# A change to a kernel

A Trainium2 kernel in Tile for eight cores. Each change is traced through the code before it is run; then its result is given, and at the end why.

## The reference

~~~python
import numpy as np
import jax
import jax.numpy as jnp
def _softmax(x, axis=-1):
    return jax.nn.softmax(x, axis=axis)
def _gelu(x):
    return jax.nn.gelu(x, approximate=True)
def _silu(x):
    return jax.nn.silu(x)
def _sigmoid(x):
    return jax.nn.sigmoid(x)
def _layernorm(x, axis=-1, eps=1e-05):
    m = jnp.mean(x, axis=axis, keepdims=True)
    v = jnp.var(x, axis=axis, keepdims=True)
    return (x - m) / jnp.sqrt(v + eps)
def _scatter_add(tgt, idx, src, axis=0):
    return tgt.at[idx].add(src)
def _segment_sum(src, seg, n):
    return jax.ops.segment_sum(src, seg, n)
kernel_name = 'mk_adj_preln_d1_adj_r2_d2340b'
def setup_float32(seed: int=0):
    np.random.seed(seed)
    _w = jnp.asarray
    def _rec_inputs():
        import jax
        import jax.numpy as jnp
        _gk = jax.random.key(0)
        x = -0.0005207 + 1.001 * jax.random.normal(jax.random.fold_in(_gk, 1), (8192, 128), jnp.float32)
        _a = jax.random.bernoulli(jax.random.fold_in(_gk, 2), 0.000244141, (8192, 8192))
        _a = jnp.logical_or(_a, jnp.swapaxes(_a, -1, -2))
        _a = jnp.logical_or(_a, jnp.eye(8192, dtype=bool))
        _af = _a.astype(jnp.float32)
        _af = _af * jax.random.uniform(jax.random.fold_in(_gk, 3), (8192, 8192), jnp.float32, 0.05, 1)
        adj = _af
        return (x, adj)
    x, adj = _rec_inputs()
    def _L0_gnn_setup():
        import jax, jax.numpy as jnp
        import numpy as np
        N = 4096
        D_IN = 128
        D_OUT = 128
        key = jax.random.key(0)
        k1, k2, k3 = jax.random.split(key, 3)
        x = jax.random.normal(k1, (N, D_IN), dtype=jnp.float32)
        adj = jax.random.uniform(k2, (N, N), dtype=jnp.float32)
        W = jax.random.normal(k3, (D_OUT, D_IN), dtype=jnp.float32) * (1.0 / np.sqrt(D_IN))
        return {'x': x, 'adj': adj, 'W': W}
    _L0_gnn_all = _L0_gnn_setup()
    _L0_gnn_in = {k: v for k, v in _L0_gnn_all.items() if k in ('W',)}
    del _L0_gnn_all
    return {'x': x, 'adj': adj, 'L0_gnn_W': _L0_gnn_in['W']}
def reference_float32(x, adj, L0_gnn_W):
    import jax
    import jax.numpy as jnp
    def _L0_gnn_ref(x, adj, W):
        import jax, jax.numpy as jnp
        import numpy as np
        N = 4096
        D_IN = 128
        D_OUT = 128
        A_hat = adj + jnp.eye(adj.shape[0], dtype=adj.dtype)
        d_inv_sqrt = jnp.sum(A_hat, axis=1) ** (-0.5)
        A_norm = d_inv_sqrt[:, None] * A_hat * d_inv_sqrt[None, :]
        support = x @ W.T
        out = A_norm @ support
        return jax.nn.relu(out)
    h = jnp.maximum(_layernorm(x, axis=-1), 0.0)
    x = x + _L0_gnn_ref(h, adj, L0_gnn_W)
    return x
_drawn_inputs = setup_float32
def setup_float32(seed=0):
    import zlib
    import numpy as np
    out = dict(_drawn_inputs(seed))
    spreads = {}
    factors = {}
    for name, (base, spread) in spreads.items():
        noise = np.random.default_rng([zlib.crc32(name.encode()), seed]).standard_normal(out[name].shape)
        drawn = base * np.exp(spread * noise) if base else spread * noise
        out[name] = jnp.asarray(drawn.astype(out[name].dtype))
    for name, factor in factors.items():
        out[name] = (out[name] * factor).astype(out[name].dtype)
    return out
def setup_inputs():
    return {k: jnp.asarray(v).astype(jnp.bfloat16) for k, v in setup_float32(0).items()}
def reference(**inputs):
    out = reference_float32(**{k: v.astype(jnp.float32) for k, v in inputs.items()})
    return jax.tree.map(lambda v: v.astype(jnp.bfloat16), out)
~~~

## The kernel

This version passes the check below.

~~~python
import concourse.bass as bass
from concourse import mybir
from concourse.libnrt import CoreAddress, get_dma_mask_from_physical, logical_to_physical_core_id
from concourse.masks import make_identity
F32 = mybir.dt.float32
BF = mybir.dt.bfloat16
U32 = mybir.dt.uint32
ACTF = mybir.ActivationFunctionType
ALU = mybir.AluOpType
ENG = mybir.EngineType
N = 8192
D = 128
R = 8
ROWS = N // R
NT = ROWS // 32
CA = [1152] * 2 + [1408] * 2 + [1536] * 14 + [1408] * 12 + [960, 704]
EARLY = 18
F = 4
PIECES = [(0, 0, 128), (1, 0, 128), (2, 0, 128), (3, 0, 64), (3, 64, 128)]
EDGES = [0, 256, 512, 768, 896, 1024]
EPS = 1e-5
UNITS = [2] * 9 + [1] * 14
BUDGET = 1550.0
SLOTS = 9
DEPTH = 6
def input_shard_spec():
    s = ("core_a", "core_b", "hbm")
    return {"x": (s, None), "adj": (s, None)}
def kernel(tc, ins, outs):
    nc = tc.nc
    x, adj, w = ins["x"], ins["adj"], ins["L0_gnn_W"]
    out = outs[0]
    ne = len(UNITS)
    starts = [sum(UNITS[:e]) for e in range(ne)]
    unit_of = [e for e in range(ne) for _ in range(UNITS[e])]
    with (
        tc.sbuf_pool(name="big", bufs=1) as big,
        tc.psum_pool(name="ps", bufs=1) as ps,
    ):
        at = big.tile([128, NT, ROWS], U32, name="at")
        h_all = big.tile([128, NT, 2, D], BF, name="h_all")
        xin = [big.tile([128, 5, 2048], BF, name="xin0"), big.tile([128, 4, 2048], BF, name="xin1")]
        gath = xin[1][:].rearrange("p t x -> p (t x)").rearrange("p (r f z) -> p r f z", r=R, f=F)
        d_sq = [big.tile([128, UNITS[e], 2], F32, name=f"d_sq{e}") for e in range(ne)]
        d_out = [big.tile([128, UNITS[e], 2], F32, name=f"d_out{e}") for e in range(ne)]
        zt = [big.tile([128, 4, D], BF, name=f"zt{k}") for k in range(4)]
        ident = big.tile([128, 128], F32, name="ident")
        identb = big.tile([128, 128], BF, name="identb")
        sel = big.tile([128, 32], BF, name="sel")
        sel2 = big.tile([128, 2, 128], BF, name="sel2")
        zero = big.tile([128, 512], BF, name="zero")
        xp = big.tile([128, 8, D], BF, name="xp")
        xn = big.tile([128, F, 2 * D], BF, name="xn")
        hs = big.tile([128, 8, D], BF, name="hs")
        st = big.tile([128, 8, 6], F32, name="st")
        mv = big.tile([128, 8, 2], F32, name="mv")
        rs = big.tile([128, 8], F32, name="rs")
        nb = big.tile([128, 8], F32, name="nb")
        wsb = big.tile([128, D], BF, name="wsb")
        wt = big.tile([128, D], BF, name="wt")
        pa = big.tile([128, NT], F32, name="pa")
        pt = big.tile([128, NT], BF, name="pt")
        pd = big.tile([128, NT], F32, name="pd")
        junk_a = big.tile([128, max(CA)], BF, name="junk_a")
        junk_d = big.tile([128, 1024], BF, name="junk_d")
        d32 = big.tile([16, 2, 32], F32, name="d32")
        tmp = big.tile([128, D], BF, name="tmp")
        xs = big.tile([128, D], BF, name="xs")
        d_nat = big.tile([128, F, 2], F32, name="d_nat")
        oT = junk_a[:, 0:ROWS]
        o_sb = gath[:, 0]
        acc = [ps.tile([128, 512], F32, name=f"acc{k}") for k in range(5)]
        y0, ca, cb = [ps.tile([128, 512], F32, name=f"y{k}") for k in range(3)]
        y = [y0, ca, cb, acc[0], acc[1], acc[2]]
        with (
            tc.collective(
                replica_groups=[list(range(R))],
                shared_outs=[h_all[:], gath],
                sems=ne + 2 * len(PIECES),
            ) as cc,
            tc.manual_schedule(),
        ):
            make_identity(nc, ident[:])
            xv = x.rearrange("(g c a e) d -> c g a (e d)", g=8, c=4, a=16)
            def load_x(c, eng):
                eng.dma_start(xp[:, 2 * c : 2 * c + 2, :].rearrange("p e d -> p (e d)"), xv[c])
            def load_half(t, h):
                nc.sync.dma_start(
                    xin[0][64 * h : 64 * h + 64, t, :],
                    adj[32 * t : 32 * t + 32, 4096 * h : 4096 * h + 4096].rearrange("b (q x) -> q b x", q=2),
                )
            load_x(0, nc.scalar)
            load_x(2, nc.scalar)
            load_half(0, 0)
            load_x(1, nc.sync)
            load_half(0, 1)
            load_x(3, nc.sync)
            load_half(1, 0)
            load_half(1, 1)
            nc.vector.memset(zero[:], 0.0)
            def slots(t, n):
                k = t % SLOTS
                return xin[0][:, k : k + n, :] if k < 5 else xin[1][:, k - 5 : k - 5 + n, :]
            def slot(t):
                return slots(t, 1)[:, 0, :]
            loads = []
            def load(t0, n):
                xt = slots(t0, n)
                for q in range(4):
                    d = nc.sync.dma_start(
                        xt[32 * q : 32 * q + 32],
                        adj[32 * t0 : 32 * t0 + 32 * n, 2048 * q : 2048 * q + 2048].rearrange(
                            "(t b) x -> b t x", b=32
                        ),
                    )
                    if len(loads) >= DEPTH:
                        tc.add_manual_dep(
                            d.ins,
                            loads[-DEPTH],
                            mybir.DependencyInfo(mybir.DependencyClass.Sync, mybir.DependencyReason.DATA),
                            reason="bounds the queue the broadcasts share",
                        )
                    loads.append(d.ins.name)
            def sums_a(t, ca):
                nc.scalar.activation(
                    out=junk_a[:, 0:ca], in_=slot(t)[:, 0:ca], func=ACTF.Copy, accum_out=pa[:, t : t + 1]
                )
            def sums_d(t, ca):
                v = slot(t)
                n = (2048 - ca) // 2
                nc.vector.scalar_tensor_tensor(
                    out=junk_d[:, 0:n],
                    in0=v[:, ca : ca + n],
                    scalar=1.0,
                    in1=v[:, ca + n : 2048],
                    op0=ALU.mult,
                    op1=ALU.add,
                    accum_out=pd[:, t : t + 1],
                )
            def flip(t):
                nc.vector.transpose(
                    out=at[:, :, 32 * t : 32 * t + 32],
                    in_=slot(t).bitcast(U32).rearrange("p (s c a) -> p c s a", s=2, a=16),
                )
            def layernorm():
                for k in range(8):
                    nc.vector.bn_stats(out=st[:, k, :], in_=xp[:, k, :])
                for k in range(8):
                    nc.vector.bn_aggr(out=mv[:, k, :], in_=st[:, k, :])
                nc.vector.tensor_scalar(
                    out=rs[:], in0=mv[:, :, 1], scalar1=EPS, scalar2=None, op0=ALU.add
                )
                nc.scalar.activation(out=rs[:], in_=rs[:], func=ACTF.Sqrt)
                nc.vector.reciprocal(out=rs[:], in_=rs[:])
                nc.vector.scalar_tensor_tensor(
                    out=nb[:], in0=mv[:, :, 0], scalar=-1.0, in1=rs[:], op0=ALU.mult, op1=ALU.mult
                )
                for k in range(4):
                    nc.scalar.activation(
                        out=hs[:, k, :], in_=xp[:, k, :], func=ACTF.Relu, scale=rs[:, k : k + 1], bias=nb[:, k : k + 1]
                    )
                for k in range(4, 8):
                    nc.gpsimd.tensor_scalar(
                        out=hs[:, k, :],
                        in0=xp[:, k, :],
                        scalar1=rs[:, k : k + 1],
                        scalar2=nb[:, k : k + 1],
                        op0=ALU.mult,
                        op1=ALU.add,
                    )
                nc.gpsimd.tensor_scalar(out=hs[:, 4:8, :], in0=hs[:, 4:8, :], scalar1=0.0, scalar2=None, op0=ALU.max)
            rowsum_ps = {}
            def rows(e):
                lo = 32 * (starts[e] // 8)
                return slice(lo, lo + 32)
            def total(e, eng):
                s = slice(starts[e], starts[e] + UNITS[e])
                eng.tensor_tensor(out=pt[:, s], in0=pa[:, s], in1=pd[:, s], op=ALU.add)
            def combine(e):
                p = (ca, cb)[e % 2][:, 0 : 2 * UNITS[e]].rearrange("p (t e) -> p t e", e=2)
                s = slice(starts[e], starts[e] + UNITS[e])
                for par in range(2):
                    nc.tensor.matmul(p[:, :, par], lhsT=sel2[:, par, :], rhs=pt[:, s], start=True, stop=True)
                rowsum_ps[e] = p
            def root(e):
                r = rows(e)
                nc.scalar.activation(out=d_sq[e][r], in_=rowsum_ps[e][r], func=ACTF.Sqrt, bias=1.0)
            def invert(e):
                r = rows(e)
                nc.vector.reciprocal(out=d_out[e][r], in_=d_sq[e][r])
            def send(e):
                s, n = starts[e], UNITS[e]
                g, k = s // 4, 2 * (s % 4)
                r = rows(e)
                z = zt[e % 4][:, 0 : 2 * n, :]
                dv = d_out[e][r].rearrange("p t e -> p (t e)").unsqueeze(2).to_broadcast([32, 2 * n, D])
                eng = nc.vector if e == ne - 1 else nc.gpsimd
                eng.tensor_tensor(out=z[r], in0=hs[r, k : k + 2 * n, :], in1=dv, op=ALU.mult)
                inc = cc.remote_dma_broadcast_einops(
                    h_all[:, s : s + n].rearrange("p t e d -> p (t e d)"),
                    z[16 * g : 16 * g + 16].rearrange("p k d -> p (k d)"),
                    remote_sem=cc.sems[e],
                    repeat="R a f -> S (R a) f",
                )
                cc.wait_inc(cc.sems[e], inc, acquire=[h_all[:, s : s + n]])
            atb = at[:].rearrange("p c i -> p (c i)").bitcast(BF).rearrange("p (c i e) -> p c e i", c=NT, e=2)
            def mm(c, par, i0, i1, stop=False):
                while i0 < i1:
                    bank = max(b for b in range(5) if EDGES[b] <= i0)
                    hi = min(i1, EDGES[bank + 1])
                    nc.tensor.matmul(
                        acc[bank][:, i0 - EDGES[bank] : hi - EDGES[bank]],
                        lhsT=h_all[:, c, par, :],
                        rhs=atb[:, c, par, i0:hi],
                        start=False,
                        stop=stop,
                        skip_group_check=True,
                    )
                    i0 = hi
            upto = [0] * ne
            def run(je, hi):
                lo = upto[je]
                if hi > lo:
                    for k in range(UNITS[je]):
                        for par in range(2):
                            mm(starts[je] + k, par, lo, hi)
                    upto[je] = hi
            def main(top, hi, budget):
                jobs = sorted(range(top + 1), key=lambda j: (j > top - 1, upto[j]))
                for je in jobs:
                    if budget <= 0:
                        break
                    cols = hi - upto[je]
                    if cols <= 0:
                        continue
                    each = max(0.53 * cols, 27.0) * 2 * UNITS[je]
                    if each > budget:
                        cols = max(64, int(cols * budget / each) // 32 * 32)
                        cols = min(cols, hi - upto[je])
                    budget -= max(0.53 * cols, 27.0) * 2 * UNITS[je]
                    run(je, upto[je] + cols)
            def fill(hi, budget=1e9, n=ne - 1):
                for je in sorted(range(n), key=lambda j: (upto[j], j)):
                    if budget <= 0:
                        break
                    budget -= max(0.53 * (hi - upto[je]), 0.0) * 2 * UNITS[je]
                    run(je, max(hi, upto[je]))
            dps = {}
            def own_sums(f, e):
                p = (cb, ca)[e % 2][0:16, 64:96]
                s = slice(16 * f, 16 * f + 16)
                nc.tensor.matmul(p, lhsT=pt[:, s], rhs=sel[:], start=True, stop=True)
                dps[f] = p
            def own_degrees(h):
                nc.scalar.activation(out=d32[:, h, :], in_=dps[h], func=ACTF.Sqrt, bias=1.0)
                nc.vector.reciprocal(out=d32[:, h, :], in_=d32[:, h, :])
            def spread(h, eng):
                for k in range(2):
                    eng.dma_start(d_nat[:, 2 * h + k, :], d32[8 * k : 8 * k + 8, h, :])
            def self_term(e):
                s = starts[e]
                for k in range(2 * UNITS[e]):
                    o = 32 * (s + k // 2) + k % 2
                    bank = max(b for b in range(5) if EDGES[b] <= o)
                    nc.tensor.matmul(
                        acc[bank][:, o - EDGES[bank] : o - EDGES[bank] + 31 : 2],
                        lhsT=zt[e % 4][:, k, :],
                        rhs=identb[:, 16 * (s // 4) : 16 * (s // 4) + 16],
                        start=False,
                        stop=False,
                        skip_group_check=True,
                    )
            nc.scalar.activation(out=rs[0:1, 0:1], in_=zero[0:1, 0:1], func=ACTF.Sqrt)
            for t in range(2, SLOTS):
                load(t, 1)
                if t == 2:
                    nc.sync.dma_start(wsb[:], w[:, :])
            nc.gpsimd.tensor_copy(identb[:], ident[:])
            nc.gpsimd.tensor_add(sel[:], ident[:, 0:32], ident[:, 32:64])
            nc.gpsimd.tensor_add(sel[:], sel[:], ident[:, 64:96])
            nc.gpsimd.tensor_add(sel[:], sel[:], ident[:, 96:128])
            for k in range(4):
                nc.gpsimd.memset(zt[k][:], 0.0)
            tp = y0[:].bitcast(BF).rearrange("p (k d) -> p k d", k=8)
            nc.tensor.transpose(tp[:, 0, :], wsb[:], identb[:])
            for k in range(5):
                nc.tensor.matmul(acc[k][:, 0:256], lhsT=zero[:, 0:128], rhs=zero[:, 0:256], start=True, stop=False, skip_group_check=True)
            layernorm()
            for par in range(2):
                nc.vector.tensor_copy(
                    sel2[:, par, :].rearrange("p (g a) -> p g a", g=8),
                    sel[:, par::2].unsqueeze(1).to_broadcast([128, 8, 16]),
                )
            nc.scalar.copy(out=wt[:], in_=tp[:, 0, :])
            pending = None
            selfs = 0
            for t in range(NT):
                e = unit_of[t]
                solo = UNITS[e] == 1
                last = t == NT - 1
                if last:
                    root(pending)
                    invert(pending)
                sums_a(t, CA[t])
                sums_d(t, CA[t])
                if t < NT - 2:
                    flip(t)
                if solo and not last:
                    total(e, nc.gpsimd)
                if pending is not None:
                    if not last:
                        root(pending)
                        invert(pending)
                    send(pending)
                    pending = None
                if t == 27:
                    own_degrees(0)
                if t + SLOTS < NT:
                    load(t + SLOTS, 1)
                if t == NT - 2:
                    nc.sync.dma_start(xn[:], x.rearrange("(f p u) d -> p f (u d)", f=F, u=2))
                    spread(0, nc.sync)
                if t == starts[e] + UNITS[e] - 1:
                    if last or not solo:
                        total(e, nc.vector)
                    combine(e)
                    if last:
                        own_sums(1, e)
                    if e == ne - 1:
                        root(e)
                        invert(e)
                        send(e)
                    else:
                        pending = e
                    if last:
                        own_degrees(1)
                        spread(1, nc.sync)
                        flip(t - 1)
                        flip(t)
                if t == 25:
                    own_sums(0, e)
                top = max([j for j in range(ne) if starts[j] + UNITS[j] - 1 <= t - (2 if t > EARLY + 2 else 3)], default=-1)
                if last:
                    fill(512, n=ne - 2)
                    fill(512)
                    for j in range(selfs, ne):
                        self_term(j)
                    fill(768, 500.0)
                else:
                    ie = e if t == starts[e] + UNITS[e] - 1 else e - 1
                    hi = min(32 * (starts[ie] + UNITS[ie]), ROWS - 64) if ie >= 0 else 0
                    main(top, hi, {NT - 4: 1300.0, NT - 3: 1800.0, NT - 2: 700.0}.get(t, BUDGET if t < 22 else 1800.0))
                    while starts[selfs] + UNITS[selfs] - 1 <= t - (2 if solo else 1):
                        self_term(selfs)
                        selfs += 1
            def pre(f):
                j = ne - 1
                for k in range(UNITS[j]):
                    for par in range(2):
                        mm(starts[j] + k, par, EDGES[f], EDGES[f + 1], stop=k == UNITS[j] - 1 and par == 1)
            def copy(f):
                (nc.vector.tensor_copy if f == 4 else nc.scalar.copy)(
                    out=oT[:, EDGES[f] : EDGES[f + 1]], in_=acc[f][:, 0 : EDGES[f + 1] - EDGES[f]]
                )
            def bank(f, u):
                return y[{(0, 1): 2, (4, 1): 5}.get((f, u), f)]
            def residual():
                nc.tensor.matmul(bank(4, 0)[:, 0:D], lhsT=identb[:], rhs=xs[:], start=True, stop=False, skip_group_check=True)
            def post(f):
                q, lo, hi = PIECES[f]
                for u in range(2):
                    nc.tensor.matmul(
                        bank(f, u)[:, D * u : D * u + D], lhsT=oT[:, 256 * q + u : 256 * q + 256 : 2], rhs=wt[:],
                        start=(u == 0 or f == 0) if f < 4 else u == 1, stop=u == 1 or f in (0, 4), skip_group_check=True,
                    )
            def finish(f):
                q, lo, hi = PIECES[f]
                split = f in (0, 4)
                for u in (1, 0) if split else (0, 1):
                    c = slice(D * u, D * u + D)
                    yu, d = bank(f, u)[lo:hi, c], d_nat[lo:hi, q, u : u + 1]
                    o, xu = o_sb[lo:hi, q, c], xn[lo:hi, q, c]
                    if split and u == 1:
                        nc.scalar.activation(out=tmp[lo:hi], in_=yu, func=ACTF.Relu, scale=d)
                    elif f == 4:
                        nc.vector.scalar_tensor_tensor(out=o, in0=yu, scalar=d, in1=xu, op0=ALU.mult, op1=ALU.max)
                    else:
                        nc.vector.scalar_tensor_tensor(out=o, in0=yu, scalar=d, in1=xu, op0=ALU.mult, op1=ALU.add)
                if f != 4:
                    c = slice(0, D if split else 2 * D)
                    nc.vector.tensor_tensor(out=o_sb[lo:hi, q, c], in0=o_sb[lo:hi, q, c], in1=xn[lo:hi, q, c], op=ALU.max)
                if split:
                    c = slice(D, 2 * D)
                    nc.vector.tensor_tensor(out=o_sb[lo:hi, q, c], in0=tmp[lo:hi], in1=xn[lo:hi, q, c], op=ALU.add)
            pre(0)
            copy(0)
            pre(1)
            copy(1)
            fill(768, 200.0)
            post(0)
            finish(0)
            fill(768, 600.0)
            post(1)
            finish(1)
            fill(768)
            pre(2)
            copy(2)
            fill(896)
            pre(3)
            copy(3)
            nc.vector.reciprocal(out=rs[:, 0:1], in_=d_nat[:, 3, 0:1])
            nc.scalar.mul(out=xs[:], in_=xn[:, 3, 0:D], mul=rs[:, 0:1])
            post(2)
            finish(2)
            fill(ROWS, 600.0)
            post(3)
            finish(3)
            fill(ROWS)
            pre(4)
            copy(4)
            residual()
            post(4)
            finish(4)
            recv = [cc.sems[ne + 2 * f : ne + 2 * f + 2] for f in range(len(PIECES))]
            sides = [(1, 4), (4, R)]
            ov = out.rearrange("(r f p u) d -> f p r (u d)", r=R, f=F, u=2)
            for arm in tc.SwitchCoreId([ENG.Pool, ENG.SP, ENG.Activation], n=128):
                rank = arm.logical % 8
                def route(src):
                    a = logical_to_physical_core_id(src, arm.node_id_4)
                    b = logical_to_physical_core_id(arm.logical - rank, arm.node_id_4)
                    to = CoreAddress.from_physical(b)
                    return to.pnc, to.rid, get_dma_mask_from_physical(a, b)
                for f, (q, p0, p1) in enumerate(PIECES):
                    if rank:
                        pnc, rid, mask = route(arm.logical)
                        cc.remote_dma(
                            gath[p0:p1, rank, q, :],
                            o_sb[p0:p1, q, :],
                            remote_sem=recv[f][rank // 4],
                            pid=pnc,
                            routing_id=rid,
                            dma_engine_mask=mask,
                        )
                    else:
                        for k, (lo, hi) in enumerate(sides):
                            inc = sum(route(arm.logical + r)[2].bit_count() for r in range(lo, hi))
                            cc.wait_inc(recv[f][k], inc, acquire=[gath[p0:p1, lo:hi, q, :]])
                if rank == 0:
                    nc.sync.dma_start(ov[0:2, :, 0, :].rearrange("f p x -> p f x"), gath[:, 0, 0:2, :])
                    for f, (q, p0, p1) in enumerate(PIECES):
                        for lo, hi in ((f < 2, 4), (4, R)):
                            eng = nc.sync
                            eng.dma_start(ov[q, p0:p1, lo:hi, :], gath[p0:p1, lo:hi, q, :])
~~~

## The check

Each version is built for the chip and then run in the instruction-level simulator with its race detector on. The run must end, and the outputs must be finite and agree with the reference within bounds. A version can fail by a data race, a semaphore race, a deadlock, NaN or inf, wrong values, a read of memory that it has not written, or a refusal by the build. The simulator fills memory that was never written with NaN and refuses most reads of bytes that still belong to an earlier tile. Tile gives a tile its slot at its first write; tiles of one tag take their slots in the order in which the code first writes them, while other ready work may be reordered; a deadlock over slots is found when the kernel is built.

## Change 1, to the kernel above

~~~diff
--- before.py
+++ after.py
@@ -17,12 +17,19 @@
 EARLY = 18
 F = 4
 PIECES = [(0, 0, 128), (1, 0, 128), (2, 0, 128), (3, 0, 64), (3, 64, 128)]
-EDGES = [0, 256, 512, 768, 896, 1024]
 EPS = 1e-5
 UNITS = [2] * 9 + [1] * 14
 BUDGET = 1550.0
 SLOTS = 9
 DEPTH = 6
+def place(t):
+    q, k = divmod(t, 8)
+    s, u = (2 * (k // 4) + k % 2, k // 2 % 2) if q == F - 1 else (k % 4, k // 4)
+    return q, s, u
+def rows_of(t):
+    q, s, u = place(t)
+    lo = 256 * q + 64 * s + u
+    return slice(lo, lo + 63, 2)
 def input_shard_spec():
     s = ("core_a", "core_b", "hbm")
     return {"x": (s, None), "adj": (s, None)}
@@ -45,12 +52,14 @@
         d_out = [big.tile([128, UNITS[e], 2], F32, name=f"d_out{e}") for e in range(ne)]
         zt = [big.tile([128, 4, D], BF, name=f"zt{k}") for k in range(4)]
         ident = big.tile([128, 128], F32, name="ident")
+        shift = big.tile([128, 8, 240], BF, name="shift")
+        sel4 = big.tile([128, 4, 128], BF, name="sel4")
         identb = big.tile([128, 128], BF, name="identb")
         sel = big.tile([128, 32], BF, name="sel")
         sel2 = big.tile([128, 2, 128], BF, name="sel2")
         zero = big.tile([128, 512], BF, name="zero")
         xp = big.tile([128, 8, D], BF, name="xp")
-        xn = big.tile([128, F, 2 * D], BF, name="xn")
+        xn = big.tile([128, 8, D], BF, name="xn")
         hs = big.tile([128, 8, D], BF, name="hs")
         st = big.tile([128, 8, 6], F32, name="st")
         mv = big.tile([128, 8, 2], F32, name="mv")
@@ -63,15 +72,15 @@
         pd = big.tile([128, NT], F32, name="pd")
         junk_a = big.tile([128, max(CA)], BF, name="junk_a")
         junk_d = big.tile([128, 1024], BF, name="junk_d")
-        d32 = big.tile([16, 2, 32], F32, name="d32")
-        tmp = big.tile([128, D], BF, name="tmp")
-        xs = big.tile([128, D], BF, name="xs")
-        d_nat = big.tile([128, F, 2], F32, name="d_nat")
-        oT = junk_a[:, 0:ROWS]
+        tmp = big.tile([128, 2, D], BF, name="tmp")
+        d_nat = big.tile([128, 8], F32, name="d_nat")
+        hT = xn[:].rearrange("p b d -> p (b d)")
+        hw = xp
         o_sb = gath[:, 0]
-        acc = [ps.tile([128, 512], F32, name=f"acc{k}") for k in range(5)]
-        y0, ca, cb = [ps.tile([128, 512], F32, name=f"y{k}") for k in range(3)]
-        y = [y0, ca, cb, acc[0], acc[1], acc[2]]
+        banks = [ps.tile([128, 512], F32, name=f"acc{k}") for k in range(6)]
+        ca, cb = [ps.tile([128, 512], F32, name=f"y{k}") for k in range(2)]
+        bank_of = [0, 1, 2, 2, 3, 3, 4, 5]
+        acc = [banks[k][:, D * (b in (3, 5)) : D * (b in (3, 5)) + D] for b, k in enumerate(bank_of)]
         with (
             tc.collective(
                 replica_groups=[list(range(R))],
@@ -87,7 +96,7 @@
             def load_half(t, h):
                 nc.sync.dma_start(
                     xin[0][64 * h : 64 * h + 64, t, :],
-                    adj[32 * t : 32 * t + 32, 4096 * h : 4096 * h + 4096].rearrange("b (q x) -> q b x", q=2),
+                    adj[rows_of(t), 4096 * h : 4096 * h + 4096].rearrange("b (q x) -> q b x", q=2),
                 )
             load_x(0, nc.scalar)
             load_x(2, nc.scalar)
@@ -109,9 +118,7 @@
                 for q in range(4):
                     d = nc.sync.dma_start(
                         xt[32 * q : 32 * q + 32],
-                        adj[32 * t0 : 32 * t0 + 32 * n, 2048 * q : 2048 * q + 2048].rearrange(
-                            "(t b) x -> b t x", b=32
-                        ),
+                        adj[rows_of(t0), 2048 * q : 2048 * q + 2048].unsqueeze(1),
                     )
                     if len(loads) >= DEPTH:
                         tc.add_manual_dep(
@@ -171,7 +178,7 @@
                 nc.gpsimd.tensor_scalar(out=hs[:, 4:8, :], in0=hs[:, 4:8, :], scalar1=0.0, scalar2=None, op0=ALU.max)
             rowsum_ps = {}
             def rows(e):
-                lo = 32 * (starts[e] // 8)
+                lo = 32 * place(starts[e])[0]
                 return slice(lo, lo + 32)
             def total(e, eng):
                 s = slice(starts[e], starts[e] + UNITS[e])
@@ -190,12 +197,13 @@
                 nc.vector.reciprocal(out=d_out[e][r], in_=d_sq[e][r])
             def send(e):
                 s, n = starts[e], UNITS[e]
-                g, k = s // 4, 2 * (s % 4)
+                q, half, u = place(s)
+                g, k = 2 * q + half // 2, 4 * (half % 2) + u
                 r = rows(e)
                 z = zt[e % 4][:, 0 : 2 * n, :]
                 dv = d_out[e][r].rearrange("p t e -> p (t e)").unsqueeze(2).to_broadcast([32, 2 * n, D])
                 eng = nc.vector if e == ne - 1 else nc.gpsimd
-                eng.tensor_tensor(out=z[r], in0=hs[r, k : k + 2 * n, :], in1=dv, op=ALU.mult)
+                eng.tensor_tensor(out=z[r], in0=hw[r, k : k + 4 * n - 1 : 2, :], in1=dv, op=ALU.mult)
                 inc = cc.remote_dma_broadcast_einops(
                     h_all[:, s : s + n].rearrange("p t e d -> p (t e d)"),
                     z[16 * g : 16 * g + 16].rearrange("p k d -> p (k d)"),
@@ -204,72 +212,51 @@
                 )
                 cc.wait_inc(cc.sems[e], inc, acquire=[h_all[:, s : s + n]])
             atb = at[:].rearrange("p c i -> p (c i)").bitcast(BF).rearrange("p (c i e) -> p c e i", c=NT, e=2)
-            def mm(c, par, i0, i1, stop=False):
-                while i0 < i1:
-                    bank = max(b for b in range(5) if EDGES[b] <= i0)
-                    hi = min(i1, EDGES[bank + 1])
-                    nc.tensor.matmul(
-                        acc[bank][:, i0 - EDGES[bank] : hi - EDGES[bank]],
-                        lhsT=h_all[:, c, par, :],
-                        rhs=atb[:, c, par, i0:hi],
-                        start=False,
-                        stop=stop,
-                        skip_group_check=True,
-                    )
-                    i0 = hi
+            started = set()
+            def into(b, **kw):
+                bank = bank_of[b]
+                nc.tensor.matmul(acc[b], start=bank not in started, skip_group_check=True, **kw)
+                started.add(bank)
+            def mm(t, b, stop=False):
+                q, half, u = place(t)
+                for j in range(2):
+                    into(
+                        b,
+                        lhsT=atb[:, 8 * q + 2 * half + j, u, 128 * b : 128 * b + 128],
+                        rhs=h_all[:, t, j, :],
+                        stop=stop and j == 1,
+                    )
             upto = [0] * ne
             def run(je, hi):
-                lo = upto[je]
-                if hi > lo:
+                for b in range(upto[je], hi):
                     for k in range(UNITS[je]):
-                        for par in range(2):
-                            mm(starts[je] + k, par, lo, hi)
-                    upto[je] = hi
-            def main(top, hi, budget):
-                jobs = sorted(range(top + 1), key=lambda j: (j > top - 1, upto[j]))
-                for je in jobs:
-                    if budget <= 0:
-                        break
-                    cols = hi - upto[je]
-                    if cols <= 0:
-                        continue
-                    each = max(0.53 * cols, 27.0) * 2 * UNITS[je]
-                    if each > budget:
-                        cols = max(64, int(cols * budget / each) // 32 * 32)
-                        cols = min(cols, hi - upto[je])
-                    budget -= max(0.53 * cols, 27.0) * 2 * UNITS[je]
-                    run(je, upto[je] + cols)
-            def fill(hi, budget=1e9, n=ne - 1):
-                for je in sorted(range(n), key=lambda j: (upto[j], j)):
-                    if budget <= 0:
-                        break
-                    budget -= max(0.53 * (hi - upto[je]), 0.0) * 2 * UNITS[je]
-                    run(je, max(hi, upto[je]))
+                        mm(starts[je] + k, b)
+                upto[je] = max(hi, upto[je])
+            def main(units, hi, budget=1e9):
+                for je in units:
+                    while upto[je] < hi and budget > 0:
+                        run(je, upto[je] + 1)
+                        budget -= 132.0 * UNITS[je]
+            def own_sums(h, e):
+                p = (cb, ca)[e % 2][:, 64:68]
+                for k in range(4):
+                    nc.tensor.matmul(
+                        p, lhsT=sel4[:, k, :], rhs=pt[:, 16 * h + k : 16 * h + 16 : 4], start=k == 0, stop=k == 3, skip_group_check=True
+                    )
+                dps[h] = p
+            def own_degrees(h):
+                nc.scalar.activation(out=d_nat[:, 4 * h : 4 * h + 4], in_=dps[h], func=ACTF.Sqrt, bias=1.0)
+                nc.vector.reciprocal(out=d_nat[:, 4 * h : 4 * h + 4], in_=d_nat[:, 4 * h : 4 * h + 4])
             dps = {}
-            def own_sums(f, e):
-                p = (cb, ca)[e % 2][0:16, 64:96]
-                s = slice(16 * f, 16 * f + 16)
-                nc.tensor.matmul(p, lhsT=pt[:, s], rhs=sel[:], start=True, stop=True)
-                dps[f] = p
-            def own_degrees(h):
-                nc.scalar.activation(out=d32[:, h, :], in_=dps[h], func=ACTF.Sqrt, bias=1.0)
-                nc.vector.reciprocal(out=d32[:, h, :], in_=d32[:, h, :])
-            def spread(h, eng):
-                for k in range(2):
-                    eng.dma_start(d_nat[:, 2 * h + k, :], d32[8 * k : 8 * k + 8, h, :])
             def self_term(e):
-                s = starts[e]
-                for k in range(2 * UNITS[e]):
-                    o = 32 * (s + k // 2) + k % 2
-                    bank = max(b for b in range(5) if EDGES[b] <= o)
-                    nc.tensor.matmul(
-                        acc[bank][:, o - EDGES[bank] : o - EDGES[bank] + 31 : 2],
-                        lhsT=zt[e % 4][:, k, :],
-                        rhs=identb[:, 16 * (s // 4) : 16 * (s // 4) + 16],
-                        start=False,
-                        stop=False,
-                        skip_group_check=True,
-                    )
+                for k in range(UNITS[e]):
+                    t = starts[e] + k
+                    q, half, u = place(t)
+                    for j in range(2):
+                        off = 112 - 32 * (t % 4) - 16 * j
+                        into(
+                            t // 4, lhsT=shift[:, 2 * q + half // 2, off : off + 128], rhs=zt[e % 4][:, 2 * k + j, :], stop=False
+                        )
             nc.scalar.activation(out=rs[0:1, 0:1], in_=zero[0:1, 0:1], func=ACTF.Sqrt)
             for t in range(2, SLOTS):
                 load(t, 1)
@@ -281,17 +268,32 @@
             nc.gpsimd.tensor_add(sel[:], sel[:], ident[:, 96:128])
             for k in range(4):
                 nc.gpsimd.memset(zt[k][:], 0.0)
-            tp = y0[:].bitcast(BF).rearrange("p (k d) -> p k d", k=8)
-            nc.tensor.transpose(tp[:, 0, :], wsb[:], identb[:])
-            for k in range(5):
-                nc.tensor.matmul(acc[k][:, 0:256], lhsT=zero[:, 0:128], rhs=zero[:, 0:256], start=True, stop=False, skip_group_check=True)
+            nc.gpsimd.memset(shift[:], 0.0)
+            nc.gpsimd.tensor_copy(shift[:, :, 112:128], identb[:].rearrange("p (g a) -> p g a", a=16))
+            nc.gpsimd.memset(sel4[:], 0.0)
+            for k in range(4):
+                nc.gpsimd.tensor_copy(sel4[:, k, 32 * k : 32 * k + 32], sel[:])
+            tw = cb[:].bitcast(BF)[:, 0:D]
+            tp = banks[4][:].bitcast(BF)
+            nc.tensor.transpose(tw, wsb[:], identb[:])
+            nc.scalar.copy(out=wt[:], in_=tw)
             layernorm()
-            for par in range(2):
+            for j in range(2):
                 nc.vector.tensor_copy(
-                    sel2[:, par, :].rearrange("p (g a) -> p g a", g=8),
-                    sel[:, par::2].unsqueeze(1).to_broadcast([128, 8, 16]),
-                )
-            nc.scalar.copy(out=wt[:], in_=tp[:, 0, :])
+                    sel2[:, j, :].rearrange("p (g a) -> p g a", g=8),
+                    sel[:, 16 * j : 16 * j + 16].unsqueeze(1).to_broadcast([128, 8, 16]),
+                )
+            def support(h):
+                for k in range(4 * h, 4 * h + 4):
+                    nc.tensor.transpose(tp[:, D * k : D * k + D], hs[:, k, :], identb[:])
+                c = slice(512 * h, 512 * h + 512)
+                nc.scalar.copy(out=hT[:, c], in_=tp[:, c])
+                for k in range(4 * h, 4 * h + 4):
+                    nc.tensor.matmul(
+                        banks[5 - 2 * h][:, D * (k % 4) : D * (k % 4) + D], lhsT=hT[:, D * k : D * k + D], rhs=wt[:],
+                        start=True, stop=True, skip_group_check=True,
+                    )
+                nc.vector.tensor_copy(hw[:, 4 * h : 4 * h + 4, :].rearrange("p k d -> p (k d)"), banks[5 - 2 * h][:])
             pending = None
             selfs = 0
             for t in range(NT):
@@ -303,7 +305,9 @@
                     invert(pending)
                 sums_a(t, CA[t])
                 sums_d(t, CA[t])
-                if t < NT - 2:
+                if t < 2:
+                    support(t)
+                if t < NT - 1:
                     flip(t)
                 if solo and not last:
                     total(e, nc.gpsimd)
@@ -318,8 +322,12 @@
                 if t + SLOTS < NT:
                     load(t + SLOTS, 1)
                 if t == NT - 2:
-                    nc.sync.dma_start(xn[:], x.rearrange("(f p u) d -> p f (u d)", f=F, u=2))
-                    spread(0, nc.sync)
+                    nc.sync.dma_start(
+                        xn[:, 0:6, :].rearrange("p (f u) d -> p f (u d)", u=2), x[0:768, :].rearrange("(f p u) d -> p f (u d)", f=3, u=2)
+                    )
+                    xl = x[768:1024, :].rearrange("(b p u) d -> u p b d", b=2, u=2)
+                    for u in range(2):
+                        nc.sync.dma_start(xn[64 * u : 64 * u + 64, 6:8, :], xl[u])
                 if t == starts[e] + UNITS[e] - 1:
                     if last or not solo:
                         total(e, nc.vector)
@@ -334,92 +342,60 @@
                         pending = e
                     if last:
                         own_degrees(1)
-                        spread(1, nc.sync)
-                        flip(t - 1)
                         flip(t)
                 if t == 25:
                     own_sums(0, e)
                 top = max([j for j in range(ne) if starts[j] + UNITS[j] - 1 <= t - (2 if t > EARLY + 2 else 3)], default=-1)
                 if last:
-                    fill(512, n=ne - 2)
-                    fill(512)
+                    main(range(ne - 2), 7)
+                    main([ne - 2], 7)
                     for j in range(selfs, ne):
                         self_term(j)
-                    fill(768, 500.0)
                 else:
-                    ie = e if t == starts[e] + UNITS[e] - 1 else e - 1
-                    hi = min(32 * (starts[ie] + UNITS[ie]), ROWS - 64) if ie >= 0 else 0
-                    main(top, hi, {NT - 4: 1300.0, NT - 3: 1800.0, NT - 2: 700.0}.get(t, BUDGET if t < 22 else 1800.0))
+                    main(
+                        sorted(range(top + 1), key=lambda j: (j > top - 1, upto[j])),
+                        min((t + 1) // 4, 7),
+                        {NT - 2: 1500.0}.get(t, BUDGET if t < 22 else 1600.0),
+                    )
                     while starts[selfs] + UNITS[selfs] - 1 <= t - (2 if solo else 1):
                         self_term(selfs)
                         selfs += 1
-            def pre(f):
-                j = ne - 1
-                for k in range(UNITS[j]):
-                    for par in range(2):
-                        mm(starts[j] + k, par, EDGES[f], EDGES[f + 1], stop=k == UNITS[j] - 1 and par == 1)
-            def copy(f):
-                (nc.vector.tensor_copy if f == 4 else nc.scalar.copy)(
-                    out=oT[:, EDGES[f] : EDGES[f + 1]], in_=acc[f][:, 0 : EDGES[f + 1] - EDGES[f]]
-                )
-            def bank(f, u):
-                return y[{(0, 1): 2, (4, 1): 5}.get((f, u), f)]
-            def residual():
-                nc.tensor.matmul(bank(4, 0)[:, 0:D], lhsT=identb[:], rhs=xs[:], start=True, stop=False, skip_group_check=True)
-            def post(f):
-                q, lo, hi = PIECES[f]
-                for u in range(2):
-                    nc.tensor.matmul(
-                        bank(f, u)[:, D * u : D * u + D], lhsT=oT[:, 256 * q + u : 256 * q + 256 : 2], rhs=wt[:],
-                        start=(u == 0 or f == 0) if f < 4 else u == 1, stop=u == 1 or f in (0, 4), skip_group_check=True,
-                    )
+            def pre(b):
+                mm(NT - 1, b, stop=True)
             def finish(f):
                 q, lo, hi = PIECES[f]
-                split = f in (0, 4)
-                for u in (1, 0) if split else (0, 1):
-                    c = slice(D * u, D * u + D)
-                    yu, d = bank(f, u)[lo:hi, c], d_nat[lo:hi, q, u : u + 1]
-                    o, xu = o_sb[lo:hi, q, c], xn[lo:hi, q, c]
-                    if split and u == 1:
-                        nc.scalar.activation(out=tmp[lo:hi], in_=yu, func=ACTF.Relu, scale=d)
-                    elif f == 4:
-                        nc.vector.scalar_tensor_tensor(out=o, in0=yu, scalar=d, in1=xu, op0=ALU.mult, op1=ALU.max)
-                    else:
-                        nc.vector.scalar_tensor_tensor(out=o, in0=yu, scalar=d, in1=xu, op0=ALU.mult, op1=ALU.add)
-                if f != 4:
-                    c = slice(0, D if split else 2 * D)
-                    nc.vector.tensor_tensor(out=o_sb[lo:hi, q, c], in0=o_sb[lo:hi, q, c], in1=xn[lo:hi, q, c], op=ALU.max)
-                if split:
-                    c = slice(D, 2 * D)
-                    nc.vector.tensor_tensor(out=o_sb[lo:hi, q, c], in0=tmp[lo:hi], in1=xn[lo:hi, q, c], op=ALU.add)
-            pre(0)
-            copy(0)
-            pre(1)
-            copy(1)
-            fill(768, 200.0)
-            post(0)
-            finish(0)
-            fill(768, 600.0)
-            post(1)
-            finish(1)
-            fill(768)
-            pre(2)
-            copy(2)
-            fill(896)
-            pre(3)
-            copy(3)
-            nc.vector.reciprocal(out=rs[:, 0:1], in_=d_nat[:, 3, 0:1])
-            nc.scalar.mul(out=xs[:], in_=xn[:, 3, 0:D], mul=rs[:, 0:1])
-            post(2)
-            finish(2)
-            fill(ROWS, 600.0)
-            post(3)
+                if f >= 3:
+                    b = 3 + f
+                    t0 = tmp[:, f - 3, :]
+                    nc.vector.scalar_tensor_tensor(
+                        out=t0, in0=acc[b], scalar=d_nat[:, b : b + 1], in1=xn[:, b, :], op0=ALU.mult, op1=ALU.add
+                    )
+                    for u in range(2):
+                        i = slice(64 * u, 64 * u + 64)
+                        nc.vector.tensor_tensor(
+                            out=o_sb[lo:hi, q, D * u : D * u + D], in0=t0[i], in1=xn[i, b, :], op=ALU.max
+                        )
+                    return
+                o, xq = o_sb[:, q, :], xn[:, 2 * q : 2 * q + 2, :].rearrange("p u d -> p (u d)")
+                if f == 0:
+                    nc.scalar.activation(out=tmp[:, 0, :], in_=acc[1], func=ACTF.Relu, scale=d_nat[:, 1:2])
+                for u in range(1 + (f > 0)):
+                    b = 2 * q + u
+                    nc.vector.scalar_tensor_tensor(
+                        out=o[:, D * u : D * u + D], in0=acc[b], scalar=d_nat[:, b : b + 1], in1=xn[:, b, :], op0=ALU.mult, op1=ALU.add
+                    )
+                c = slice(0, D if f == 0 else 2 * D)
+                nc.vector.tensor_tensor(out=o[:, c], in0=o[:, c], in1=xq[:, c], op=ALU.max)
+                if f == 0:
+                    nc.vector.tensor_tensor(out=o[:, D : 2 * D], in0=tmp[:, 0, :], in1=xq[:, D : 2 * D], op=ALU.add)
+            for f in range(3):
+                pre(2 * f)
+                pre(2 * f + 1)
+                finish(f)
+            pre(6)
             finish(3)
-            fill(ROWS)
-            pre(4)
-            copy(4)
-            residual()
-            post(4)
+            main(range(ne - 1), 8)
+            pre(7)
             finish(4)
             recv = [cc.sems[ne + 2 * f : ne + 2 * f + 2] for f in range(len(PIECES))]
             sides = [(1, 4), (4, R)]
~~~

### Trace

1. Hunks in order.
 - `EDGES` goes; `place` and `rows_of` arrive.
 - New tiles are `shift` [128,8,240] and `sel4` [128,4,128]. `xn` becomes [128,8,D], `tmp` [128,2,D] and `d_nat` [128,8]; `d32`, `xs` and `oT` go. Aliases are `hT` on `xn` and `hw` on `xp`.
 - PSUM becomes six `banks` plus `ca`, `cb`, with eight `acc` views of 128 columns.
 - Loads take strided adjacency rows.
 - `rows`, `send`, `mm`, `run`, `main`, `own_sums`, `own_degrees` and `self_term` are rewritten. Zeroing matmuls, `spread` and `fill` go.
 - `support(h)` is added, `flip(30)` moves earlier, the `xn` load is re-laid, and the tail uses `pre` and `finish` only.
 - Semaphores, `PIECES` and the gather are unchanged.

2. SBUF bytes per partition.
 - `at` 131072, `h_all` 16384 and `xin` 36864 make 184320.
 - 46 small degree tiles at 32 make 1472; `zt` is 4096.
 - `ident`, `identb`, `sel`, `sel2` and `zero` make 2368; `xp`, `xn` and `hs` make 6144.
 - `st`, `mv`, `rs` and `nb` make 320; `wsb` and `wt` 512; `pa`, `pt` and `pd` 320.
 - `junk_a` and `junk_d` make 5120; `tmp` and `d_nat` 544; `shift` 3840; `sel4` 1024.
 - The total is 210080 against about 208 KiB usable, as the Trainium skill's SBUF page gives it. It fits with about 2,750 spare; any hidden builder tiles are not printed. PSUM is 6 + 2 = 8 banks.

3. Row mapping.
 - `place(0)` is (0,0,0), rows 0,2..62. `place(5)` is (0,1,1), rows 65..127 odd. `place(31)` has k=7, s=3, u=1, so lo = 961 and the slice is 961:1024:2, 32 rows with the last at 1023.
 - In q=3 the eight k give (s,u) = (0,0),(1,0),(0,1),(1,1),(2,0),(3,0),(2,1),(3,1): each once.
 - The load source `.unsqueeze(1)` is [32,1,2048], the shape of `xt[32*q : 32*q + 32]`.

4. Does `send` pick the matching rows?
 - `xv` puts local row 128g+32c+2a+e at partition 16g+a, index 2c+e.
 - Tile (q,s,u) row m is 256q+64s+u+2m, so g = 2q+s//2 and index = 4(s%2)+2(m//16)+u.
 - `k : k + 4 * n - 1 : 2` gives k,k+2 for n=1. For n=2, u=1 it is 1:8:2, four entries. Two-tile units start at even t up to 16, so s is 0 or 2 and both tiles share g and u.
 - z therefore holds (tile, j=m//16), a=m%16. The partitions of `rows(e)`, 32q to 32q+31, contain both g.
 - `sel2` picks `sel[:, 16j+a]`, so `combine` gives the sum of row 16j+a at partition 16g+a, the same order.

5. Does `mm` contract like with like?
 - `flip` puts adjacency column 1024r+32c+2a+e at partition 16r+a, block c, half e.
 - `h_all[16r+a, t, j]` is local row 256q+64s+u+2(16j+a) = 32(8q+2s+j)+2a+u.
 - `atb[:, 8 * q + 2 * half + j, u, ...]` is exactly that. The 128 stationary columns are `at` positions 128b..128b+127, tiles 4b..4b+3.
 - Main's limit `min((t + 1) // 4, 7)` at t=3 is 1, after `flip(3)`. At t=30 it is 7, tiles to 27. Block 7 waits for `main(range(ne - 1), 8)` and `pre(7)`, after `flip(31)`.

6. Self term.
 - `off` = 112-32(t%4)-16j runs from 112 to 0, and off+128 is at most 240.
 - Nonzero columns land at m = 32(t%4)+16j+a, the `at` position of that row. The nonzero row 16g+a selects the sent z.
 - Could the rest of `zt` be unwritten? `nc.gpsimd.memset(zt[k][:], 0.0)` covers all of it.
 - Is `zt[e % 4]` overwritten too early? A solo unit is consumed once its tile is at most t-2, while the fourth later unit is sent at least two iterations after that.

7. Are accumulation bits safe where blocks share a bank?
 - `bank_of` pairs 2,3 in bank 2 and 4,5 in bank 3. `started` gives one start per bank, at its first matmul in program order.
 - The Trainium skill's PSUM page says such a start clears bits for the whole bank, and a later unflagged matmul overwrites where the bit is clear. Block 3's first matmul writes its full 128x128, so it needs no zero seed.
 - Earlier users are banks 5 and 3 in `support`, and bank 4 for transposes. All are done by t=1, before the first `into` there (self terms at t ≥ 16), and the copies out precede in program order.
 - Every `support` matmul has start=True and disjoint columns, with no accumulation across them.

8. `support`.
 - `tp` is bank 4 as 1024 bf16, and `hs[:, k]` goes to columns 128k. `hT` is [din,row] and `wt` is the transpose of W, so the product is h @ W.T.
 - `hw` overwrites `xp`. All layernorm readers, ScalarE and GpSimd, are issued before, and dependencies are tracked on the tile.
 - The first reader is `send(0)` at t=2, after `support(1)`.
 - `wt` is copied before use. `tw` lies in `cb`, first used by `combine(1)` at t=3.

9. Degrees.
 - `pt[:, 16h+k : 16h+16 : 4]` has four tiles. `sel4[:, k]` places them at partitions 32k+b, giving column n = block 4h+n.
 - At t=25 e=16, so the product is in `cb`. `combine(17)` at t=26 touches only columns 0:2 there, so data at 64:68 survives to t=27; clearing bits leaves data.
 - At t=31 e=22 uses `cb` again while `combine(22)` is in `ca`. The second half needs tiles 16..31, and `total(e, nc.vector)` comes first.

10. Tail.
 - For q<3, block b partition p is row 256q+2p+b%2, matching `xn[:, 0:6]`. Blocks 6 and 7 hold 768+128(b-6)+2(p%64)+p//64, matching the two `xl[u]` loads into partitions 64u.
 - `o_sb[lo:hi, 3, D*u:]` takes `t0[i]` and `xn[i, b]`. Both inputs start at 64u, the same quadrant, so the hang form in the Trainium skill's VectorE page does not arise. The output starts at 0 or 64 with 64 lanes.
 - max(y·d+x, x) equals relu(y·d)+x. For f=0, the u=1 half uses Relu plus an add.
 - The last unit's tile 31 reaches all eight blocks through `pre`.
 - The `xn` load at t=30 overwrites `hT`, last read at t=1.

11. Cross-core order.
 - PE waits for units up to `top`, by the same expression. Each core's `combine` precedes that iteration's `main`, so no cycle appears.
 - Peers write `gath` only after `pre`, which needs rank 0's last send. Rank 0's last reads of those slots (tiles 23..26) precede that send on VectorE, and on ScalarE before `root(22)`.
 - `o_sb` is written by VectorE, and only after `pre`.

12. Weighing. Every traced index, bank and order agrees. The riskiest new access is block 3 or 5 starting unflagged in a shared bank; `start=bank not in started` closes it. The remainder is builder limits on space and the 64-partition shift. A pass is forecast.

Verdict before the run: it passes the check (chance of passing: 83 in 100).

### Result

The version passed the check.

## Why change 1 passed

A near version gave wrong values:

~~~text
AssertionError: relative error 1.367923e-01 > 2e-2
assert 0.1367922697040934 < 0.02
~~~

From that version to this one:

~~~diff
--- before.py
+++ after.py
@@ -80,5 +80,6 @@
         banks = [ps.tile([128, 512], F32, name=f"acc{k}") for k in range(6)]
         ca, cb = [ps.tile([128, 512], F32, name=f"y{k}") for k in range(2)]
-        acc = [banks[k][:, c : c + D] for k, c in ((0, 0), (1, 0), (2, 0), (2, D), (3, 0), (3, D), (4, 0), (5, 0))]
+        bank_of = [0, 1, 2, 2, 3, 3, 4, 5]
+        acc = [banks[k][:, D * (b in (3, 5)) : D * (b in (3, 5)) + D] for b, k in enumerate(bank_of)]
         with (
             tc.collective(
@@ -214,6 +215,7 @@
             started = set()
             def into(b, **kw):
-                nc.tensor.matmul(acc[b], start=b not in started, skip_group_check=True, **kw)
-                started.add(b)
+                bank = bank_of[b]
+                nc.tensor.matmul(acc[b], start=bank not in started, skip_group_check=True, **kw)
+                started.add(bank)
             def mm(t, b, stop=False):
                 q, half, u = place(t)
~~~

The likeliest place to break is two output blocks sharing one PSUM bank. `bank_of = [0, 1, 2, 2, 3, 3, 4, 5]` puts blocks 2 and 3 in bank 2, and blocks 4 and 5 in bank 3.

The rule comes from the Trainium skill's PSUM page. A matmul with the start flag clears the written bits of the whole 2 KiB bank on the quadrants it writes. A later matmul without the flag overwrites where the bit is clear and adds where it is set.

In the passing version `into` passes `start=bank not in started`, so each bank gets one start. The other block's first matmul finds its 128 columns clear and overwrites them. No zero seed is needed.

The near version tested `b not in started`, so each block raised its own start. Block 3's start cleared the bits under block 2's partial sum, and block 2's next matmul replaced that sum. The same holds for blocks 4 and 5. Whatever the earlier block had gathered was lost, but all values stayed finite. This agrees with `relative error 1.367923e-01 > 2e-2`. The message names no block, but the only behavioural difference between the versions is that key, since the `acc` views are the same. The passing version was not run on a chip.

The trace in hindsight. The forecast was right. Step 7 decided it: one start per bank, and a partner block that overwrites on clear bits. The near version's error confirms that this was the live risk.

Step 8 has one false phrase: "All layernorm readers, ScalarE and GpSimd". `nc.vector.bn_stats` reads `xp` on VectorE too. It precedes the `hw` write on that engine, and its results feed the later layernorm steps, so the conclusion stands. Step 1 also misstates the tail: it does not use `pre` and `finish` only, since `main(range(ne - 1), 8)` runs between `finish(3)` and `pre(7)`, as step 5 itself says.

The recounts of 210080 bytes, the row mapping and the tile and bank numbers agree with the code.

The pass settles step 12's doubts about space in the builder and the 64-partition shift in `finish`. Step 2 left hidden builder tiles open, as they are not printed.

To carry over. When a change packs several accumulation groups that are open at once into one PSUM bank on the same quadrants, check that the start flag is keyed by bank rather than by group, and that each later group's first matmul covers its own columns on clear bits.
